# A change to a kernel

A Trainium2 kernel in raw Bass. Each change is traced through the code before it is run; then its result is given, and at the end why.

## The inputs

From the reference program:

~~~python
kernel_name = 'mk_lm_tower_d1_tok_ids1024_r4_4f51e9'
~~~

The reference program's inputs, by name, type and shape:

~~~text
x: int32 [8, 256]
L0_tok_level_emb: float32 [32, 256]
L0_attn_Wq: float32 [256, 256]
L0_attn_bq: float32 [256]
L0_attn_Wk: float32 [256, 256]
L0_attn_bk: float32 [256]
L0_attn_Wv: float32 [256, 256]
L0_attn_bv: float32 [256]
L0_attn_Wo: float32 [256, 256]
L0_attn_bo: float32 [256]
L0_attn_Er: float32 [512, 16]
L0_ffn_norm1_w: float32 [256]
L0_ffn_norm2_w: float32 [256]
L0_ffn_wq: float32 [256, 256]
L0_ffn_wk: float32 [256, 256]
L0_ffn_wv: float32 [256, 256]
L0_ffn_wo: float32 [256, 256]
L0_ffn_router_w: float32 [256, 8]
L0_ffn_sh_gate: float32 [256, 512]
L0_ffn_sh_up: float32 [256, 512]
L0_ffn_sh_down: float32 [512, 256]
L0_ffn_e_gate: float32 [8, 256, 512]
L0_ffn_e_up: float32 [8, 256, 512]
L0_ffn_e_down: float32 [8, 512, 256]
~~~

## The kernel

This version passes the check below. Parts that the changes do not touch are left out, as marked.

~~~python
import concourse.bass as bass
from concourse import mybir
from contextlib import ExitStack
F32 = mybir.dt.float32
F32R = mybir.dt.float32r
BF16 = mybir.dt.bfloat16
I32 = mybir.dt.int32
U32 = mybir.dt.uint32
ALU = mybir.AluOpType
ACT = mybir.ActivationFunctionType
AX = mybir.AxisListType
B, S, D = 8, 256, 256
T = B * S
H, DK = 16, 16
L = 32
E, F = 8, 512
P = 128
NT = T // P
DC = D // P
FC = F // P
# ... lines 21 to 28 stand in the diff
BP = 2
NPAIR = B // BP
QI = 16
STEPS = P // QI
COLS = BP * H * QI
PADV = 32
RB = 3
# ... lines 36 to 43 stand in the diff
    return [str(i) for i in range(n)]
def first(i):
    return isinstance(i, int) and i == 0
class Chain:
    def __init__(self, eng, sem):
        self.eng, self.sem, self.base, self.k, self.trip, self.per = eng, sem, 0, 0, None, 0
    def enter(self, trip, per):
        self.base, self.k, self.trip, self.per = self.base + self.k, 0, trip, per
    def leave(self, trips):
        assert self.k == self.per, self.k
        self.base, self.k, self.trip = self.base + trips * self.per, 0, None
    def __call__(self, ins, apart=None):
# ... lines 56 to 61 left out
def build_program(nc, a, outs):
    ctx = ExitStack()
    with ctx:
        def sem(name):
            return ctx.enter_context(nc.semaphore(name))
        def kept(name, shape, dt):
            return ctx.enter_context(nc.sbuf_tensor(name, shape, dt))
        g = Shared()
        g.sem = sem
        g.ps = ctx.enter_context(nc.psum_tensor("ps", [P, 8, 512], F32))
# ... lines 72 to 84 stand in the diff
        g.SG, g.SU = kept("SG", [P, DC, F], F32), kept("SU", [P, DC, F], F32)
        g.SD = kept("SD", [P, FC, D], F32)
        g.s_sw, g.s_zd = sem("shared_w"), sem("zeroed")
        g.s_ld = [sem("fa_load" + n) for n in names(RB)]
        with ExitStack() as mid:
            g.A = mid.enter_context(nc.sbuf_tensor("arena", [P, ARENA], F32))
            g.QK = g.A[0:KP + 1, 0:QK_WORDS].bitcast(BF16).rearrange("p (r k h t) -> p r k h t", r=RB, k=2, h=H)
            g.OT = mid.enter_context(nc.sbuf_tensor("OT", [P, NT, NG, P], F32))
            with ExitStack() as low:
                def lo(name, shape, dt):
                    return low.enter_context(nc.sbuf_tensor(name, shape, dt))
# ... lines 96 to 108 left out
def split(eng, do, src, rest, rest2, out):
    do(eng.tensor_copy(out[0], src))
    do(eng.tensor_tensor(rest, src, out[0], ALU.subtract))
    do(eng.tensor_copy(out[1], rest))
    do(eng.tensor_tensor(rest2, rest, out[1], ALU.subtract))
# ... lines 114 to 120 stand in the diff
    with ExitStack() as c:
        def sb(n, sh, dt):
            return c.enter_context(nc.sbuf_tensor("t_" + n, sh, dt))
        tok, tokf = sb("tok", [B, S], I32), sb("tokf", [B, S], F32)
        acc, Dl, nD, rD, zer, lev = (sb(n, [B, S], F32) for n in ("acc", "Dl", "nD", "rD", "zer", "lev"))
        sel, lvl = sb("sel", [B, B, L3], F32), sb("lvl", [L3, 1], F32)
        emb, xt, bo = sb("emb", [L, D], F32), sb("xt", [L, D], F32), sb("bo", [L, D], F32)
# ... lines 128 to 134 stand in the diff
        qkT = sb("qkT", [KP, 2, H, L], BF16)
        er, e1, e2 = sb("er", [P, 4, DK], F32), sb("e1", [P, 4, DK], F32), sb("e2", [P, 4, DK], F32)
# ... lines 137 to 142 left out
        with nc.Block() as block:
            @block.sync
            def _(sp):
                sp.dma_start(emb[:], a["emb"]).then_inc(s_in[1], 16)
                sp.dma_start(g.identF[:], a["ident"]).then_inc(s_in[4], 16)
                sp.dma_start(tok[:], a["x"]).then_inc(s_in[0], 16)
# ... lines 149 to 157 stand in the diff
            def _(act):
                for n, w in enumerate((a["WqT"], a["WkT"], a["WvT"])):
                    act.dma_start(W[:, n], w).then_inc(s_in[2], 16)
                act.dma_start(bias[:], a["bias"]).then_inc(s_in[6], 16)
                act.dma_start(bo[:], a["bo"]).then_inc(s_in[6], 16)
                copy = lambda out, in_: nc.scalar.activation(out, in_, ACT.Copy)
# ... lines 164 to 172 left out
            def _(pool):
                G = nc.gpsimd
# ... lines 175 to 177 left out
                G.tensor_tensor(mv[:, 3:4], mv[:, 2:3], half[:], ALU.pow).then_inc(s_rs, 1)
                pool.wait_ge(s_in[3], 16)
                split(G, do, er[:], e1[:], e2[:], [x[:] for x in eparts])
# ... lines 181 to 187 stand in the diff
                split(G, do, rr[:], rr1[:], rr2[:], [rparts[:, n] for n in range(3)])
# ... lines 189 to 271 left out
def level_attention(nc, g):
    sem, ps = g.sem, g.ps
    (s_evac, s_mx, s_tr, s_m, s_qp, s_qb, s_ap, s_ab, s_vp, s_vs, s_pv, s_ot, s_ms, s_apart) = (
        sem("la_" + n) for n in ("evac halfmax turned max q_made q_kept a_made a_kept "
                                 "v_made v_kept pv out init apart").split())
    s_built, s_ready, s_exp = ([sem("la_" + n + k) for k in names(2)] for n in ("built", "ready", "exp"))
    NS = 2 * STEPS
    UN = H // 2
    FIRST = ((6, 7), (2, 3))
    with ExitStack() as c:
        def sb(n, sh, dt):
            return c.enter_context(nc.sbuf_tensor("la_" + n, sh, dt))
# ... lines 284 to 290 stand in the diff
        SA, SM = (rows[:, VW + k * COLS:VW + (k + 1) * COLS].bitcast(BF16).rearrange("p (n c) -> p n c", n=2) for k in range(2))
# ... lines 292 to 295 left out
        with nc.Block() as block:
# ... lines 297 to 302 left out
            def _(pe):
                mm = nc.tensor.matmul
                def make_unit(pair, half, u, made, banks=(6, 7), kept=None):
                    kept = made + 1 if kept is None else kept
# ... lines 307 to 463 left out
GT = 2
GN = NT // GT
GC = GT * P
# ... lines 467 to 471 left out
        for grp in range(NG):
# ... lines 473 to 493 left out
    rows = g.ps[:, 0:GT].rearrange("p k (h d) -> p (k h) d", d=PADV)
# ... lines 495 to 500 left out
def head_buffers(g, c, nc, tag):
    def sb(n, sh):
        return c.enter_context(nc.sbuf_tensor(tag + n, sh, F32))
    s = Shared()
    s.OTs, s.AT, s.ATT, s.rec = sb("OTs", [P, GT, NG, P]), sb("AT", [P, GT, D]), sb("ATT", [P, DC, GC]), sb("rec", [P, GT * H])
    s.ots, s.rows, s.recip, s.at, s.att, s.attc = (g.sem(tag + n) for n in ("ots", "rows", "recip", "at", "att", "attc"))
    return s
def project(nc, g, a):
    sem, ps = g.sem, g.ps
    (s_h, s_hs, s_var, s_rs, s_x, s_ms, s_r2, s_hn, s_ht, s_htc, s_moved, s_v, s_vk, s_dv, s_half, s_apart) = (
        sem("pj_" + n) for n in "h hs var rs x ms r2 hn ht htc moved v vkept dve half apart".split())
    s_q, s_hi, s_r1, s_mi, s_lo = ([sem("pj_" + n + k) for k in "qk"] for n in ("made_", "high_", "rest_", "mid_", "low_"))
    with ExitStack() as c:
        def sb(n, sh, dt):
            return c.enter_context(nc.sbuf_tensor("pj_" + n, sh, dt))
        s = head_buffers(g, c, nc, "pj_")
        st, mv, half = sb("st", [P, GT, 6], F32), sb("mv", [P, GT, 8], F32), sb("half", [P, GT], F32)
        hn, hT = sb("hn", [P, GT, D], F32), sb("hT", [P, DC, GC], F32)
# ... lines 519 to 525 stand in the diff
            def _(sp):
# ... lines 527 to 549 stand in the diff
                nc.gpsimd.memset(half[:], -0.5).then_inc(s_half, 1)
                pool.wait_ge(s_half, 1)
                def powers(t):
                    pool.wait_ge(s_var, t + 1)
                    nc.gpsimd.tensor_tensor(mv[:, :, 3], mv[:, :, 2], half[:], ALU.pow).then_inc(s_rs, 1)
                    pool.wait_ge(s_ms, t + 1)
# ... lines 556 to 564 stand in the diff
                for n in range(2):
                    low(GN - 1, n)
            @block.tensor
            def _(pe):
                mm = nc.tensor.matmul
# ... lines 570 to 604 left out
                def trip(t, ahead):
                    if ahead:
                        pe_turn_rows(nc, pe, g, s, t + 2)
                    output(t + 1)
                    turn_normed(t)
                    if ahead:
                        pe_turn_att(nc, pe, g, s, t + 2)
                    for n in range(2):
                        query_key(t, n)
                    value(t)
# ... lines 615 to 622 left out
            def _(act):
                def copy(out, in_):
                    return nc.scalar.activation(out, in_, ACT.Copy)
                def residual(i):
                    act.wait_ge(s_h, i + 1)
                    copy(g.HS[:, bass.ds(i * GT, GT)], ps[:, 3].rearrange("p (k d) -> p k d", d=D)).then_inc(s_hs, 1)
                def turned(i):
                    act.wait_ge(s_ht, i + 1)
# ... lines 631 to 641 stand in the diff
                copy(hT[0:1, 0, 0:1], g.identF[0:1, 0:1]).then_inc(s_vk, 1)
# ... lines 643 to 646 left out
                def trip(t, ahead):
                    residual(t + 1)
                    turned(t)
                    if ahead:
                        act_keep_att(nc, act, g, s, t + 2, s_h)
                    for n in range(2):
                        high(t, n)
# ... lines 654 to 660 stand in the diff
                for n in range(2):
                    high(GN - 1, n)
# ... lines 663 to 666 left out
            def _(dve):
                V = nc.vector
# ... lines 669 to 675 stand in the diff
                        do(V.bn_stats(st[:, k], g.HS[:, bass.ds(i * GT + k, 1)].rearrange("p o d -> p (o d)")), s_apart)
                        do(V.bn_aggr(mv[:, k, 0:2], st[:, k]))
                    V.tensor_scalar(mv[:, :, 2], mv[:, :, 1], LN_EPS, None, ALU.add).then_inc(s_var, 1)
                def layer_norm(i):
                    dve.wait_ge(s_rs, i + 1)
                    do(V.tensor_tensor(mv[:, :, 6], mv[:, :, 3], mv[:, :, 3], ALU.mult))
# ... lines 682 to 688 stand in the diff
                    dve.wait_ge(s_r2, i + 1)
# ... lines 690 to 699 stand in the diff
                    dve_divide_heads(nc, dve, g, s, i)
# ... lines 701 to 705 left out
                def trip(t, ahead, fetch):
                    if ahead:
                        dve_divide_heads(nc, dve, g, s, t + 2)
                    if fetch:
                        dve_fetch_sums(nc, dve, g, s, t + 3)
                    moments(t + 1)
                    layer_norm(t + 1)
# ... lines 713 to 730 stand in the diff
        sem("fa_" + n) for n in "scores max turned minus row less exp pv out values pad".split())
    s_ld, QK = g.s_ld, g.QK
    HP = H // 2
# ... lines 734 to 740 stand in the diff
        m = sb("m", [P, 2, H, 2], BF16)
# ... lines 742 to 745 left out
        with nc.Block() as block:
            @block.sync
            def _(sp):
                for b in range(RB, B):
                    sp.wait_ge(s_lg, (b - RB + 1) * HP)
                    load_packed(g, sp, b, b % RB)
            @block.tensor
# ... lines 753 to 768 stand in the diff
                    nc.tensor.transpose(MX, m[:, b % 2, hh * H // 2:(hh + 1) * H // 2].rearrange("p h f -> p (h f)"), g.identB[:]).then_inc(s_mt, 1)
                def less_max(x):
                    b, hp = divmod(x, HP)
# ... lines 772 to 776 left out
                    if x >= 2:
                        pe.wait_ge(s_exp, x - 1)
                    for k in range(2):
                        h = 2 * hp + k
                        for jh in range(2):
# ... lines 782 to 812 stand in the diff
                do(nc.gpsimd.memset(Vs[:, :, :, :, DK:PADV], 0.0))
# ... lines 814 to 822 left out
            def _(act):
# ... lines 824 to 838 left out
                for x in range(PAIRS):
                    act.wait_ge(s_lg, x + 1)
                    y = x // 2
                    if x % 2 == 0 and y >= 2:
                        act.wait_ge(s_pv, y - 1)
                    nc.scalar.activation(PT[:, y % 2, 2 * (x % 2):2 * (x % 2) + 2], ps[:, 2 + 2 * (x % 2):4 + 2 * (x % 2)].rearrange("p k (j i) -> p k j i", j=2),
# ... lines 845 to 851 stand in the diff
# ... lines 852 to 856 left out
def route(nc, g, a):
    sem, ps = g.sem, g.ps
    (s_in, s_h, s_x2, s_var, s_r2, s_hn, s_ht, s_htc, s_h2, s_lg, s_lgk, s_dv, s_half, s_kept, s_apart) = (
        sem("rt_" + n) for n in "in h x2 var r2 hn ht htc h2 logits lkept dve half kept apart".split())
    with ExitStack() as c:
        def sb(n, sh, dt):
            return c.enter_context(nc.sbuf_tensor("rt_" + n, sh, dt))
        s = head_buffers(g, c, nc, "rt_")
        st, mv, half = sb("st", [P, GT, 6], F32), sb("mv", [P, GT, 6], F32), sb("half", [P, GT], F32)
        X2, hn, hT = sb("X2", [P, GT, D], F32), sb("hn", [P, GT, D], F32), sb("hT", [P, DC, GC], F32)
        w2, W, rw = sb("w2", [P, D], F32), sb("W", [P, DC, D], F32), sb("rw", [P, DC, E], F32)
        with nc.Block() as block:
# ... lines 869 to 876 left out
            def _(pool):
                nc.gpsimd.memset(half[:], -0.5).then_inc(s_half, 1)
                pool.wait_ge(s_half, 1)
                with pool.Fori(0, GN) as t:
# ... lines 881 to 887 stand in the diff
# ... lines 888 to 914 left out
                def trip(t, ahead):
                    if ahead:
                        pe_turn_rows(nc, pe, g, s, t + 2)
                    output(t + 1)
                    turn_normed(t)
                    if ahead:
                        pe_turn_att(nc, pe, g, s, t + 2)
                    logits(t)
# ... lines 923 to 943 left out
            def _(dve):
                V = nc.vector
                do = Chain(dve, s_dv)
                def moments(i):
# ... lines 948 to 954 stand in the diff
                        do(V.bn_aggr(mv[:, k, 0:2], st[:, k]))
# ... lines 956 to 978 left out
                def trip(t, ahead, fetch):
                    if ahead:
                        dve_divide_heads(nc, dve, g, s, t + 2)
                    if fetch:
                        dve_fetch_sums(nc, dve, g, s, t + 3)
                    moments(t + 1)
                    rms_norm(t + 1)
                    keep_logits(t)
# ... lines 987 to 993 left out
def experts(nc, g, a, outs):
# ... lines 995 to 1008 stand in the diff
            return c.enter_context(nc.sbuf_tensor("ex_" + n, sh, dt))
        WG, WU, WD = sb("WG", [P, E, DC, F], F32), sb("WU", [P, E, DC, F], F32), sb("WD", [P, E, FC, D], F32)
        SG, SU, SD = g.SG, g.SU, g.SD
# ... lines 1012 to 1032 stand in the diff
                        sp.dma_start(o[:, e], a[i][e].rearrange("(c p) f -> p c f", p=P)).then_inc(s_w, 16)
# ... lines 1034 to 1055 stand in the diff
                for t in range(NT):
# ... lines 1057 to 1070 stand in the diff
                def up(tg, fs):
# ... lines 1072 to 1079 left out
                def down(tg):
# ... lines 1081 to 1146 left out
            def _(act):
# ... lines 1148 to 1158 left out
                def rows_gate(s, n):
                    act.wait_ge(s_xT, s + 1)
                    A(xT[:, n], ps[:, 6, 0:D].rearrange("p (c i) -> p c i", c=DC), ACT.Copy).then_inc(s_xTc, 1)
                    act.wait_ge(s_g, s + 1)
                    A(sl[:, n], ps[:, n], ACT.Silu).then_inc(s_si, 1)
                rows_gate(0, 0)
# ... lines 1165 to 1173 stand in the diff
                do = Chain(dve, s_dv)
                def acc(tg):
# ... lines 1176 to 1183 stand in the diff
                def largest(f):
                    for t in range(f * NT // FC, (f + 1) * NT // FC):
                        do(V.max(v8[:, t], g.LG[:, t]))
                        do(V.max_index(ix[:, t], v8[:, t], g.LG[:, t]))
# ... lines 1188 to 1194 stand in the diff
                    V.memset(ones[:], 1.0).then_inc(s_m, 1)
# ... lines 1196 to 1202 left out
                    V.tensor_tensor(ed[:], p[:, :, 2], p[:, :, 1], ALU.subtract).then_inc(s_dd, 1)
                    dve.wait_ge(s_ee, 1)
# ... lines 1205 to 1210 stand in the diff
                    do(V.tensor_tensor_scan(flat(run), flat(tot), zer[:], 0.0, ALU.add, ALU.add))
# ... lines 1212 to 1222 left out
                    for n in range(2):
# ... lines 1224 to 1234 stand in the diff
                        dve.wait_ge(s_sil, n + 1)
                        if tg:
                            dve.wait_ge(s_y, tg)
# ... lines 1238 to 1245 left out
                def hidden(s, n):
                    dve.wait_ge(s_u, s + 1)
                    dve.wait_ge(s_si, s + 1)
                    V.tensor_tensor(hd[:, n], ps[:, 2 + n], sl[:, n], ALU.mult).then_inc(s_h, 1)
# ... lines 1250 to 1276 stand in the diff
    from concourse.bass_utils import run_bass_kernel_spmd
    def given(name):
        return np.asarray(inputs[name])
    def rows(w):
        return np.ascontiguousarray(w.reshape(DC, P, -1).transpose(1, 0, 2))
    sel = np.zeros((B, B, L3), np.float32)
    sel[np.arange(B), np.arange(B)] = 1
# ... lines 1284 to 1290 stand in the diff
        ident=np.eye(P, dtype=np.float32), bo=np.ascontiguousarray(np.broadcast_to(given("L0_attn_bo"), (L, D))),
        bias=np.ascontiguousarray(np.broadcast_to(np.stack([given("L0_attn_b" + k) for k in "qkv"]), (L, 3, D))),
        w1=np.ascontiguousarray(np.broadcast_to(given("L0_ffn_norm1_w"), (P, D))),
# ... lines 1294 to 1297 left out
        rw=rows(given("L0_ffn_router_w")),
# ... lines 1299 to 1305 stand in the diff
~~~

## The check

Each version is built for the chip and then run in the instruction-level simulator with its race detector on. The run must end, and the outputs must be finite and agree with the reference within bounds. A version can fail by a data race, a semaphore race, a deadlock, NaN or inf, wrong values, a read of memory that it has not written, or a refusal by the build. The simulator fills memory that was never written with NaN and refuses most reads of bytes that still belong to an earlier tile.

## Change 1, to the kernel above

~~~diff
--- before.py
+++ after.py
@@ -21,8 +21,8 @@
 QK_SCALE = 1.0 / DK ** 0.5
 EMB_SCALE = 0.15
 LN_EPS, RMS_EPS = 1e-5, 1e-6
-LEFT = (0, 0, 1, 0, 2, 1)
-RIGHT = (0, 1, 0, 2, 0, 1)
+LEFT = (0, 1, 2, 0, 1, 0)
+RIGHT = (0, 0, 0, 1, 1, 2)
 SLOTS = len(LEFT)
 KP = SLOTS * DK
 L3 = 3 * L
@@ -36,8 +36,9 @@
 ARENA = 4 * H * S
 QK_WORDS = RB * H * S
 SLOTS_X = (2 * T + E * (P - 1)) // P
-RING = 4
 NG = H // 4
+PAY = 4
+DX = D + PAY
 class Shared:
     pass
 def names(n):
@@ -72,13 +73,12 @@
         g.identF = kept("identF", [P, P], F32)
         g.identB = kept("identB", [P, P], BF16)
         g.negIB = kept("negIB", [P, P], BF16)
-        g.xs = nc.dram_tensor("expert_in", [SLOTS_X * P, D], F32, kind="Internal").ap()
-        g.ys = nc.dram_tensor("expert_out", [SLOTS_X * P, D], F32, kind="Internal").ap()
+        g.xs = nc.dram_tensor("expert_in", [SLOTS_X * P, DX], F32, kind="Internal").ap()
         g.qd = nc.dram_tensor("qk_parts", [2, B, 3, D, S], BF16, kind="Internal").ap()
         g.HS = kept("HS", [P, NT, D], F32)
         g.V2 = kept("V2", [P, NT, H, DK], F32)
         g.H2T = g.V2[:].rearrange("p t h d -> p (t h d)").rearrange("p (c t) -> p c t", c=DC)
-        g.XS = kept("XS", [P, NT, D], F32)
+        g.XS = kept("XS", [P, NT, DX], F32)
         g.pick = kept("pick", [P, 2, NT, E], F32)
         g.share = kept("share", [P, NT, 2], F32)
         g.LG = kept("LG", [P, NT, E], F32)
@@ -114,7 +114,7 @@
     do(eng.tensor_copy(out[2], rest2))
 def tables(nc, g, a):
     sem, ps = g.sem, g.ps
-    s_in = [sem("in_" + n) for n in ("tok", "tab", "w", "er", "id", "wo", "bias")]
+    s_in = [sem("in_" + n) for n in ("tok", "tab", "w", "er", "id", "wo", "bias", "dump")]
     s_dve, s_act, s_pool = sem("tab_dve"), sem("tab_act"), sem("tab_pool")
     s_lv, s_lvp, s_ln, s_xt, s_xtc, s_proj, s_sp, s_qkT, s_qkTc, s_ac, s_er, s_erT, s_idb, s_rs, s_zero = (
         sem("tab_" + n) for n in "levels levelsB norm xT xTc proj split qkT qkTc ac er erT idb rstd zero".split())
@@ -128,7 +128,8 @@
         st, mv, half = sb("st", [L, 6], F32), sb("mv", [L, 4], F32), sb("half", [L, 1], F32)
         xT = sb("xT", [P, DC, L], F32)
         W = g.A[:, 0:3 * DC * D].rearrange("p (n c d) -> p n c d", n=3, c=DC)
-        zfill = g.SG[:].rearrange("p c f -> p (c f)")[:, 0:3 * D]
+        zfill = g.SG[:].rearrange("p c f -> p (c f)")[:, 0:3 * DX]
+        dump = sb("dump", [P, 3], F32)
         bias, tab, r1, r2 = (g.A[0:L, (6 + 3 * k) * D:(9 + 3 * k) * D].rearrange("p (n d) -> p n d", n=3) for k in range(4))
         parts = [sb("part" + i, [L, 3, D], BF16) for i in names(3)]
         KT = sb("KT", [L, H, KP], BF16)
@@ -149,9 +150,10 @@
                 sp.dma_start(sel[:], a["sel"]).then_inc(s_in[0], 16)
                 sp.dma_start(lvl[:], a["lvl"]).then_inc(s_in[0], 16)
                 sp.dma_start(er[:], a["er"]).then_inc(s_in[3], 16)
+                sp.dma_start(dump[:], a["dump"]).then_inc(s_in[7], 16)
                 sp.dma_start(g.WoT[:], a["WoT"]).then_inc(s_in[5], 16)
                 sp.wait_ge(s_zero, 1)
-                sp.dma_start(g.xs.rearrange("(n p r) d -> p n (r d)", r=3, p=P), zfill.unsqueeze(1).to_broadcast([P, SLOTS_X // 3, 3 * D])
+                sp.dma_start(g.xs.rearrange("(n p r) d -> p n (r d)", r=3, p=P), zfill.unsqueeze(1).to_broadcast([P, SLOTS_X // 3, 3 * DX])
                              ).then_inc(g.s_zd, 16)
                 sp.wait_ge(s_in[5], 16)
             @block.scalar
@@ -181,7 +183,9 @@
                 for n in range(SLOTS):
                     do(G.tensor_copy(EP[:, :, n], eparts[RIGHT[n]][:]))
                 G.memset(half[:], -0.5).then_inc(s_er, 1)
-                G.memset(zfill, 0.0).then_inc(s_zero, 1)
+                do(G.memset(zfill, 0.0))
+                pool.wait_ge(s_in[7], 16)
+                G.tensor_copy(zfill.rearrange("p (r d) -> p r d", r=3)[:, :, D], dump[:]).then_inc(s_zero, 1)
                 pool.wait_ge(s_in[6], 32)
                 pool.wait_ge(s_ln, 2)
                 do(G.tensor_tensor(rr[:], emb[:], bo[:], ALU.add))
@@ -284,7 +288,7 @@
         def flat(x, pattern):
             return x[:].rearrange(pattern)
         QB = flat(g.V2, "p t h d -> p (t h d)").bitcast(BF16)[0:KP].rearrange("p (f b h i) -> p f b h i", f=2, b=BP, h=H)
-        AQ = flat(g.XS, "p t d -> p (t d)").bitcast(BF16)[0:L3].rearrange("p (f b h i) -> p f b h i", f=2, b=BP, h=H)
+        AQ = flat(g.XS, "p t d -> p (t d)")[:, 0:NT * D].bitcast(BF16)[0:L3].rearrange("p (f b h i) -> p f b h i", f=2, b=BP, h=H)
         rows = flat(g.HS, "p t d -> p (t d)")
         VW = BP * 2 * H * PADV
         Vs = rows[:, 0:VW].rearrange("p (b j h d) -> p b j h d", b=BP, j=2, h=H)
@@ -519,7 +523,7 @@
         w1 = sb("w1", [P, D], F32)
         W = sb("W", [P, 3, DC, D], F32)
         r1 = sb("r1", [P, 2, DC * GC], F32)
-        parts = sb("parts", [P, 2, 3, DC * GC], BF16)
+        parts = g.A[:, QK_WORDS:QK_WORDS + 6 * DC * GC].bitcast(BF16).rearrange("p (r k a x) -> p r k a x", r=2, k=2, a=3)
         qd = g.qd.rearrange("k b a (m p) t -> k p b (a m) t", p=P)
         with nc.Block() as block:
             @block.sync
@@ -527,23 +531,12 @@
                 sp.dma_start(w1[:], a["w1"]).then_inc(s_moved, 16)
                 for n, w in enumerate((a["wq"], a["wk"], a["wv"])):
                     sp.dma_start(W[:, n], w).then_inc(s_moved, 16)
-                def store(t):
+                def store(t, r):
                     for k in range(2):
                         sp.wait_ge(s_lo[k], t + 1)
-                        sp.dma_start(qd[k, :, bass.ds(t, 1)], parts[:, k].rearrange("p a (m t) -> p (a m) t", m=DC).unsqueeze(1)).then_inc(s_moved, 16)
-                for t in range(2):
-                    store(t)
-                for b in range(RB):
-                    sp.wait_ge(s_moved, 64 + (b + 2) * 32)
-                    if b == 0:
-                        load_packed(g, sp, 0, 0)
-                        store(2)
-                    elif b == 1:
-                        load_packed(g, sp, 1, 1)
-                        store(3)
-                load_packed(g, sp, 2, 2)
-                with sp.Fori(4, GN) as t:
-                    store(t)
+                        sp.dma_start(qd[k, :, bass.ds(t, 1)], parts[:, r, k].rearrange("p a (m t) -> p (a m) t", m=DC).unsqueeze(1)).then_inc(s_moved, 16)
+                for t in range(GN):
+                    store(t, t % 2)
                 sp.wait_ge(s_moved, 64 + GN * 32)
             @block.gpsimd
             def _(pool):
@@ -556,9 +549,9 @@
                     nc.gpsimd.tensor_tensor(mv[:, :, 5], mv[:, :, 4], half[:], ALU.pow).then_inc(s_r2, 1)
                 def low(i, n):
                     pool.wait_ge(s_mi[n], i + 1)
-                    nc.gpsimd.tensor_tensor(parts[:, n, 2], r1[:, n], parts[:, n, 1], ALU.subtract).then_inc(s_lo[n], 1)
+                    nc.gpsimd.tensor_tensor(parts[:, i % 2, n, 2], r1[:, n], parts[:, i % 2, n, 1], ALU.subtract).then_inc(s_lo[n], 1)
                 powers(0)
-                with pool.Fori(0, GN - 1) as t:
+                for t in range(GN - 1):
                     powers(t + 1)
                     for n in range(2):
                         low(t, n)
@@ -631,11 +624,12 @@
                     copy(hT[:], ps[:, 4].rearrange("p (c t) -> p c t", c=DC)).then_inc(s_htc, 1)
                 def high(i, n):
                     act.wait_ge(s_q[n], i + 1)
-                    act.wait_ge(s_moved, i * 32 + 64)
-                    copy(parts[:, n, 0], ps[:, 5 + n]).then_inc(s_hi[n], 1)
+                    if i >= 2:
+                        act.wait_ge(s_moved, (i - 1) * 32 + 64)
+                    copy(parts[:, i % 2, n, 0], ps[:, 5 + n]).then_inc(s_hi[n], 1)
                 def mid(i, n):
                     act.wait_ge(s_r1[n], i + 2)
-                    copy(parts[:, n, 1], r1[:, n]).then_inc(s_mi[n], 1)
+                    copy(parts[:, i % 2, n, 1], r1[:, n]).then_inc(s_mi[n], 1)
                 def value(i):
                     act.wait_ge(s_v, i + 1)
                     copy(g.V2[:, bass.ds(i * GT, GT)], ps[:, 7].rearrange("p (k h d) -> p k h d", h=H, d=DK)).then_inc(s_vk, 1)
@@ -654,7 +648,9 @@
                     mid(t, 0)
                     value(t)
                     mid(t, 1)
-                with act.Fori(0, GN - 2) as t:
+                    if 2 <= t < 2 + RB:
+                        load_packed(g, act, t - 2, t - 2)
+                for t in range(GN - 2):
                     trip(t, True)
                 trip(GN - 2, False)
                 turned(GN - 1)
@@ -669,7 +665,7 @@
                 do = Chain(dve, s_dv)
                 def rest(i, n):
                     dve.wait_ge(s_hi[n], i + 1)
-                    V.tensor_tensor(r1[:, n], ps[:, 5 + n], parts[:, n, 0], ALU.subtract).then_inc(s_r1[n], 1)
+                    V.tensor_tensor(r1[:, n], ps[:, 5 + n], parts[:, i % 2, n, 0], ALU.subtract).then_inc(s_r1[n], 1)
                 def moments(i):
                     dve.wait_ge(s_hs, i + 1)
                     for k in range(GT):
@@ -682,7 +678,7 @@
                     do(V.tensor_tensor(mv[:, :, 6], mv[:, :, 6], mv[:, :, 1], ALU.mult))
                     V.tensor_scalar(mv[:, :, 4], mv[:, :, 6], RMS_EPS, None, ALU.add).then_inc(s_ms, 1)
                     for k in range(GT):
-                        V.tensor_scalar(g.XS[:, bass.ds(i * GT + k, 1)], g.HS[:, bass.ds(i * GT + k, 1)], mv[:, k, 0:1], mv[:, k, 3:4],
+                        V.tensor_scalar(g.XS[:, bass.ds(i * GT + k, 1), 0:D], g.HS[:, bass.ds(i * GT + k, 1)], mv[:, k, 0:1], mv[:, k, 3:4],
                                         ALU.subtract, ALU.mult).then_inc(s_x, 1)
                 def rms_norm(i):
                     dve.wait_ge(s_x, i * GT + GT)
@@ -690,10 +686,10 @@
                     if not first(i):
                         dve.wait_ge(s_ht, i)
                     for k in range(GT):
-                        V.scalar_tensor_tensor(hn[:, k:k + 1], g.XS[:, bass.ds(i * GT + k, 1)], mv[:, k, 5:6], w1[:].unsqueeze(1),
+                        V.scalar_tensor_tensor(hn[:, k:k + 1], g.XS[:, bass.ds(i * GT + k, 1), 0:D], mv[:, k, 5:6], w1[:].unsqueeze(1),
                                                ALU.mult, ALU.mult).then_inc(s_hn, 1)
                 for n in range(2):
-                    V.memset(parts[0:1, n, 0, 0:1], 0.0).then_inc(s_r1[n], 1)
+                    V.memset(r1[0:1, n, 0:1], 0.0).then_inc(s_r1[n], 1)
                     dve.wait_ge(s_r1[n], 1)
                 dve_fetch_sums(nc, dve, g, s, 0)
                 for i in range(2):
@@ -713,18 +709,19 @@
                     rest(t, 0)
                     rms_norm(t + 1)
                     rest(t, 1)
-                with dve.Fori(0, GN - 3) as t:
-                    do.enter(t, 2 + 2 * GT)
+                for t in range(GN - 3):
                     trip(t, True, True)
-                do.leave(GN - 3)
                 trip(GN - 3, True, False)
                 trip(GN - 2, False, False)
                 for n in range(2):
                     rest(GN - 1, n)
-def load_packed(g, sp, b, ring):
-    for k, side in enumerate((LEFT, RIGHT)):
-        for n in range(SLOTS):
-            sp.dma_start(g.QK[n * DK:(n + 1) * DK, ring, k], g.qd[k, b, side[n]].rearrange("(d h) t -> d h t", h=H)).then_inc(g.s_ld[ring], 16)
+def load_packed(g, eng, b, ring):
+    rows = lambda k, a, n: g.qd[k, b, a:a + n].rearrange("a (d h) t -> (a d) h t", h=H)
+    for at, n in ((0, 3), (3, 2), (5, 1)):
+        to = slice(at * DK, (at + n) * DK)
+        eng.dma_start(g.QK[to, ring, 0], rows(0, 0, n)).then_inc(g.s_ld[ring], 16)
+        same = g.qd[1, b, RIGHT[at]:RIGHT[at] + 1].rearrange("a (d h) t -> a d (h t)", h=H).to_broadcast([n, DK, H * S])
+        eng.dma_start(g.QK[to, ring, 1], same).then_inc(g.s_ld[ring], 16)
 def full_attention(nc, g):
     sem, ps = g.sem, g.ps
     (s_sc, s_max, s_mt, s_mtc, s_row, s_lg, s_exp, s_pv, s_ot, s_vs, s_pad) = (
@@ -734,7 +731,7 @@
     PAIRS = B * HP
     HALF = HP // 2
     LEAD = HP
-    LOADED = 2 * SLOTS * 16
+    LOADED = 2 * 3 * 16
     with ExitStack() as c:
         def sb(n, sh, dt):
             return c.enter_context(nc.sbuf_tensor("fa_" + n, sh, dt))
@@ -753,16 +750,15 @@
             def _(pe):
                 mm = nc.tensor.matmul
                 def scores(x):
-                    b, hp = divmod(x, HP)
-                    if hp == 0:
+                    b, h = divmod(x, H)
+                    if h == 0:
                         pe.wait_ge(s_ld[b % RB], (b // RB + 1) * LOADED)
-                    for h in (2 * hp, 2 * hp + 1):
-                        if b * H + h >= 2:
-                            pe.wait_ge(s_max, b * H + h - 1)
-                        for half in range(2):
-                            last = mm(ps[:, h % 2, half * S:(half + 1) * S], QK[0:KP, b % RB, 0, h, half * P:(half + 1) * P], QK[0:KP, b % RB, 1, h],
-                                      start=True, stop=True)
-                        last.then_inc(s_sc, 1)
+                    if x >= 2:
+                        pe.wait_ge(s_max, x - 1)
+                    for half in range(2):
+                        last = mm(ps[:, h % 2, half * S:(half + 1) * S], QK[0:KP, b % RB, 0, h, half * P:(half + 1) * P], QK[0:KP, b % RB, 1, h],
+                                  start=True, stop=True)
+                    last.then_inc(s_sc, 1)
                 def turn_max(q):
                     b, hh = divmod(q, 2)
                     pe.wait_ge(s_max, (q + 1) * H // 2)
@@ -782,31 +778,36 @@
                             last = mm(ps[:, 2 + 2 * (x % 2) + k, jh * S:(jh + 1) * S], QK[:, b % RB, 1, h, jh * P:(jh + 1) * P], QK[:, b % RB, 0, h],
                                       start=True, stop=True)
                     last.then_inc(s_lg, 1)
-                def weigh(y):
+                def weigh(y, jhs):
                     b, grp = divmod(y, NG)
-                    if grp == 0:
-                        pe.wait_ge(s_vs, b + 1)
-                    pe.wait_ge(s_exp, 2 * y + 2)
-                    if y % 2 == 0 and y:
-                        pe.wait_ge(s_ot, y // 2)
-                    for jh in range(2):
+                    if jhs[0] == 0:
+                        if grp == 0:
+                            pe.wait_ge(s_vs, b + 1)
+                        pe.wait_ge(s_exp, 2 * y + 2)
+                        if y % 2 == 0 and y:
+                            pe.wait_ge(s_ot, y // 2)
+                    for jh in jhs:
                         for k in range(4):
                             last = mm(ps[32 * k:32 * k + PADV, 6, (y % 2) * S:(y % 2 + 1) * S],
                                       Vs[:, b % 2, jh, 4 * grp + k], PT[:, y % 2, k, jh], start=jh == 0, stop=jh == 1, skip_group_check=True)
-                    last.then_inc(s_pv, 1)
-                for x in range(LEAD):
+                    if jhs[-1] == 1:
+                        last.then_inc(s_pv, 1)
+                for x in range(2 * LEAD):
                     scores(x)
-                    if x == HALF:
+                    if x == H // 2 + 1:
                         turn_max(0)
                 for x in range(PAIRS):
+                    ahead = 2 * (x + LEAD)
+                    if ahead < B * H:
+                        scores(ahead)
                     less_max(x)
-                    if x + LEAD < PAIRS:
-                        scores(x + LEAD)
+                    if ahead < B * H:
+                        scores(ahead + 1)
                     if x % HALF == 0 and x // HALF + 1 < 2 * B:
                         turn_max(x // HALF + 1)
-                    if x % 2 == 0 and x:
-                        weigh(x // 2 - 1)
-                weigh(PAIRS // 2 - 1)
+                    if x >= 2:
+                        weigh(x // 2 - 1, (x % 2,))
+                weigh(PAIRS // 2 - 1, (0, 1))
             @block.gpsimd
             def _(pool):
                 do = Chain(pool, s_pad)
@@ -845,7 +846,7 @@
                                          ACT.Exp, scale=QK_SCALE).then_inc(s_exp, 1)
                     if x % HALF == 0 and x // HALF + 1 < 2 * B:
                         max_row(x // HALF + 1)
-                    if x % 4 == 0 and x:
+                    if x % 4 == 1 and x >= 5:
                         keep_out(x // 4 - 1)
                 keep_out(PAIRS // 4 - 1)
             @block.vector
@@ -881,7 +882,7 @@
                     pool.wait_ge(s_var, t + 1)
                     nc.gpsimd.tensor_tensor(mv[:, :, 4], mv[:, :, 3], half[:], ALU.pow).then_inc(s_r2, 1)
                     pool.wait_ge(s_hn, t * GT + GT)
-                    nc.gpsimd.tensor_copy(g.XS[:, bass.ds(t * GT, GT)], hn[:]).then_inc(s_kept, 1)
+                    nc.gpsimd.tensor_copy(g.XS[:, bass.ds(t * GT, GT), 0:D], hn[:]).then_inc(s_kept, 1)
             @block.tensor
             def _(pe):
                 mm = nc.tensor.matmul
@@ -948,7 +949,7 @@
                     dve.wait_ge(s_h, i + 1)
                     if not first(i):
                         dve.wait_ge(s_hn, i * GT)
-                    V.tensor_tensor(X2[:], ps[:, 3].rearrange("p (k d) -> p k d", d=D), g.XS[:, bass.ds(i * GT, GT)], ALU.add).then_inc(s_x2, 1)
+                    V.tensor_tensor(X2[:], ps[:, 3].rearrange("p (k d) -> p k d", d=D), g.XS[:, bass.ds(i * GT, GT), 0:D], ALU.add).then_inc(s_x2, 1)
                     dve.wait_ge(s_x2, i + 1)
                     for k in range(GT):
                         do(V.bn_stats(st[:, k], X2[:, k]), s_apart)
@@ -995,14 +996,12 @@
     sem, ps = g.sem, g.ps
     (s_hid, s_sil, s_act_, s_y, s_acc, s_out, s_c, s_m, s_cnt, s_dv, s_pos, s_sc) = (
         sem("ex_" + n) for n in "hidden silu act y acc out consts member count dve places scattered".split())
-    (s_xT, s_xTc, s_g, s_u, s_si, s_h, s_hT, s_hTc, s_yd, s_yk, s_fin) = (
-        sem("slot_" + n) for n in "xT xTc gate up silu hid hidT hidTc down ykept sum".split())
+    (s_xT, s_xTc, s_g, s_u, s_si, s_h, s_hT, s_hTc, s_yd, s_yk, s_pay, s_apart) = (
+        sem("slot_" + n) for n in "xT xTc gate up silu hid hidT hidTc down ykept payload apart".split())
     s_d, s_e, s_dd, s_ee = (sem("top_" + n) for n in "diff exp diff2 exp2".split())
     s_w = sem("ex_w")
     s_x = [sem("slot_x" + n) for n in names(2)]
-    s_yst = [sem("slot_stored" + n) for n in names(2)]
-    s_ga = [sem("pick" + n) for n in names(RING)]
-    s_o = [sem("out" + n) for n in names(2)]
+    s_add = [sem("slot_added" + n) for n in names(2)]
     NS = SLOTS_X
     with ExitStack() as c:
         def sb(n, sh, dt):
@@ -1012,21 +1011,21 @@
         sil, hidS = sb("sil", [P, 2, 512], F32), sb("hidS", [P, FC, 512], F32)
         v8, ix, es = sb("v8", [P, NT, E], F32), sb("ix", [P, NT, E], U32), sb("es", [P, NT, E], F32)
         fx, p, ed, iota = sb("fx", [P, NT, 2], F32), sb("p", [P, NT, 4], F32), sb("ed", [P, NT], F32), sb("iota", [P, E], F32)
-        before, ones, place, tile_no = sb("before", [P, P], F32), sb("ones", [P, P], BF16), sb("place", [P, E, NT], F32), sb("tile_no", [1, NS, E], F32)
+        before, ones, place, tile_no = sb("before", [P, P], F32), sb("ones", [P, P], BF16), sb("place", [P, E, NT], F32), sb("tile_no", [P, NS, E], F32)
         befB, mem = sb("befB", [P, P], BF16), sb("mem", [P, E, NT], BF16)
         tot, run, cnt, base = sb("tot", [P, E, NT], F32), sb("run", [P, E, NT], F32), sb("cnt", [P, E], F32), sb("base", [P, E], F32)
         zer, tl, incl, cmp_ = sb("zer", [P, E * NT], F32), sb("tl", [P, E], F32), sb("incl", [P, E], F32), sb("cmp", [P, E, NT], F32)
         pos, pp, pf, pidx = sb("pos", [P, E, NT], F32), sb("pp", [P, NT, E], F32), sb("pf", [P, 2, NT], F32), sb("pidx", [P, 2, NT], U32)
-        ce, ef, eid = sb("ce", [1, NS, E], F32), sb("ef", [1, NS], F32), sb("eid", [1, NS], I32)
-        XR, xT = sb("XR", [P, 2, D], F32), sb("xT", [P, 2, DC, P], F32)
+        ce, ef, eo, eid = sb("ce", [P, NS, E], F32), sb("ef", [P, NS], F32), sb("eo", [1, NS], F32), sb("eid", [1, NS], I32)
+        ids = sb("ids", [P, NT], F32)
+        XR, xT = sb("XR", [P, 2, DX], F32), sb("xT", [P, 2, DC, P], F32)
         sl, hd, hT, Y = sb("sl", [P, 2, F], F32), sb("hd", [P, 2, F], F32), sb("hT", [P, 2, FC, P], F32), sb("Y", [P, 2, D], F32)
-        O = sb("O", [P, 2, D], F32)
-        G = hidS[:].rearrange("p r (n d) -> p r n d", n=2)
-        ov = outs.rearrange("(t p) d -> t p d", p=P)
+        part, wt, row, to = sb("part", [P, 2, 2], F32), sb("wt", [P, 2], F32), sb("row", [P, 2], F32), sb("to", [P, 2], U32)
+        ov = outs[0:T].rearrange("(t p) d -> p t d", p=P)
         with nc.Block() as block:
             @block.sync
             def _(sp):
-                for o, i in ((before, "before"), (place, "place"), (tile_no, "tile_no"), (iota, "iota")):
+                for o, i in ((before, "before"), (place, "place"), (tile_no, "tile_no"), (iota, "iota"), (ids, "ids")):
                     sp.dma_start(o[:], a[i]).then_inc(s_c, 16)
                 for e in range(E):
                     for o, i in ((WG, "e_gate"), (WU, "e_up"), (WD, "e_down")):
@@ -1034,22 +1033,17 @@
                 sp.wait_ge(s_sc, NT * 2 * 16)
                 for n in range(2):
                     sp.dma_start(XR[:, n], g.xs[n * P:(n + 1) * P]).then_inc(s_x[n], 16)
+                for tg in range(4):
+                    sp.wait_ge(s_acc, tg + 1)
+                    sp.dma_start(ov[:, 4 * tg:4 * tg + 4], g.HS[:, 4 * tg:4 * tg + 4]).then_inc(s_out, 16)
                 def load_slot(s, n):
                     sp.wait_ge(s_xT, s - 1)
+                    sp.wait_ge(s_pay, s - 1)
                     sp.dma_start(XR[:, n], g.xs[bass.ds(s * P, P)]).then_inc(s_x[n], 16)
-                def store_slot(s, n):
-                    sp.wait_ge(s_yk, s + 2)
-                    sp.dma_start(g.ys[bass.ds(s * P, P)], Y[:, n]).then_inc(s_yst[n], 16)
                 load_slot(2, 0)
                 with sp.Fori(0, NS // 2 - 1) as t:
                     load_slot(2 * t + 3, 1)
-                    store_slot(2 * t, 0)
                     load_slot(2 * t + 4, 0)
-                    store_slot(2 * t + 1, 1)
-                for k in range(NS - 3, NS):
-                    store_slot(k, k % 2)
-                for n in range(2):
-                    sp.wait_ge(s_o[n], NT // 2 * 16)
             @block.gpsimd
             def _(pool):
                 pool.wait_ge(s_pos, 1)
@@ -1057,14 +1051,20 @@
                     for n in range(2):
                         nc.gpsimd.indirect_dma_start(out=g.xs, out_offset=bass.IndirectOffsetOnAxis(ap=pidx[:, n, t:t + 1], axis=0),
                                                      in_=g.XS[:, t], in_offset=None).then_inc(s_sc, 16)
+                def add_slot(s, n, before):
+                    if not first(s):
+                        pool.wait_ge(s_add[1 - n], before)
+                    pool.wait_ge(s_yk, s + 2)
+                    pool.sem_inc(s_apart)
+                    nc.gpsimd.indirect_dma_start(out=outs, out_offset=bass.IndirectOffsetOnAxis(ap=to[:, n:n + 1], axis=0),
+                                                 in_=Y[:, n], in_offset=None, compute_op=ALU.add).then_inc(s_add[n], 16)
+                pool.wait_ge(s_out, 64)
+                add_slot(0, 0, 0)
+                with pool.Fori(0, NS // 2) as t:
+                    add_slot(2 * t + 1, 1, t * 16 + 16)
+                    add_slot(2 * t + 2, 0, t * 16 + 16)
                 for n in range(2):
-                    pool.wait_ge(s_yst[n], (NS - n + 1) // 2 * 16 + 16)
-                for t in range(NT):
-                    if t >= RING:
-                        pool.wait_ge(s_fin, 2 * (t - RING + 1))
-                    for n in range(2):
-                        nc.gpsimd.indirect_dma_start(out=G[:, t % RING, n], out_offset=None, in_=g.ys,
-                                                     in_offset=bass.IndirectOffsetOnAxis(ap=pidx[:, n, t:t + 1], axis=0)).then_inc(s_ga[t % RING], 16)
+                    pool.wait_ge(s_add[n], (NS + 1 - n) // 2 * 16)
             @block.tensor
             def _(pe):
                 mm = nc.tensor.matmul
@@ -1165,9 +1165,6 @@
                 with act.Fori(0, NS // 2) as t:
                     rows_gate(2 * t + 1, 1)
                     rows_gate(2 * t + 2, 0)
-                for t in range(NT):
-                    act.wait_ge(s_fin, 2 * t + 2)
-                    act.dma_start(ov[t], O[:, t % 2]).then_inc(s_o[t % 2], 16)
             @block.vector
             def _(dve):
                 V = nc.vector
@@ -1176,8 +1173,6 @@
                     dve.wait_ge(s_y, tg + 1)
                     V.tensor_tensor(g.HS[:, 4 * tg:4 * tg + 4], ps[:, 4:6].rearrange("p a (k d) -> p (a k) d", d=D),
                                     g.HS[:, 4 * tg:4 * tg + 4], ALU.add).then_inc(s_acc, 1)
-                for n in range(2):
-                    V.memset(Y[0:1, n, 0:1], 0.0).then_inc(s_yst[n], 16)
                 V.memset(sl[0:1, 0, 0:1], 0.0).then_inc(s_yk, 1)
                 flat = lambda x: x[:].rearrange("p e t -> p (e t)")
                 per_e = lambda x: x[:].unsqueeze(2).to_broadcast([P, E, NT])
@@ -1188,7 +1183,7 @@
                 def picks():
                     V.tensor_tensor(es[:], v8[:], v8[:, :, 0:1].to_broadcast([P, NT, E]), ALU.subtract).then_inc(s_d, 1)
                     do(V.tensor_copy(fx[:], ix[:, :, 0:2]))
-                    dve.wait_ge(s_c, 64)
+                    dve.wait_ge(s_c, 80)
                     for n in range(2):
                         do(V.tensor_tensor(g.pick[:, n], iota[:].unsqueeze(1).to_broadcast([P, NT, E]),
                                            fx[:, :, n:n + 1].to_broadcast([P, NT, E]), ALU.is_equal))
@@ -1205,6 +1200,9 @@
                     do(V.tensor_scalar(p[:, :, 3], ed[:], 1.0, None, ALU.add))
                     do(V.reciprocal(g.share[:, :, 0], p[:, :, 3]))
                     do(V.tensor_tensor(g.share[:, :, 1], g.share[:, :, 0], ed[:], ALU.mult))
+                    do(V.tensor_copy(g.XS[:, :, D], ids[:]))
+                    do(V.tensor_copy(g.XS[:, :, D + 1], fx[:, :, 0]))
+                    do(V.tensor_copy(g.XS[:, :, D + 2:D + 4], g.share[:]))
                 def places():
                     dve.wait_ge(s_cnt, 1)
                     do(V.tensor_copy(flat(tot), ps[:, 7, P:2 * P]))
@@ -1224,11 +1222,11 @@
                         do(V.tensor_tensor(pp[:], pos[:].rearrange("p e t -> p t e"), g.pick[:, n], ALU.mult))
                         do(V.reduce_sum(pf[:, n], pp[:], AX.X))
                     V.tensor_copy(pidx[:], pf[:]).then_inc(s_pos, 1)
-                    do(V.tensor_tensor(ce[:], tile_no[:], incl[0:1].unsqueeze(1).to_broadcast([1, NS, E]), ALU.is_ge))
+                    do(V.tensor_tensor(ce[:], tile_no[:], incl[:].unsqueeze(1).to_broadcast([P, NS, E]), ALU.is_ge))
                     do(V.reduce_sum(ef[:], ce[:], AX.X))
                     do(V.tensor_scalar(ef[:], ef[:], float(E - 1), None, ALU.min))
-                    do(V.tensor_scalar(ef[:], ef[:], float(DC * F), None, ALU.mult))
-                    V.tensor_copy(eid[:], ef[:]).then_inc(s_pos, 1)
+                    do(V.tensor_scalar(eo[:], ef[0:1], float(DC * F), None, ALU.mult))
+                    V.tensor_copy(eid[:], eo[:]).then_inc(s_pos, 1)
                 for tg in range(4):
                     for f in range(FC):
                         n = tg * FC + f
@@ -1250,27 +1248,40 @@
                 def keep_turned(s, n):
                     dve.wait_ge(s_hT, s + 1)
                     V.tensor_copy(hT[:, n].rearrange("p f i -> p (f i)"), ps[:, 4]).then_inc(s_hTc, 1)
-                def keep_y(s, n, stored):
+                def payload(s, n, loaded):
+                    dve.wait_ge(s_x[n], loaded)
+                    own = ef[:, bass.ds(s, 1)]
+                    V.scalar_tensor_tensor(part[:, n, 0:1], XR[:, n, D + 1:D + 2], own, XR[:, n, D + 2:D + 3], ALU.is_equal, ALU.mult)
+                    do(V.scalar_tensor_tensor(part[:, n, 1:2], XR[:, n, D + 1:D + 2], own, XR[:, n, D + 3:D + 4], ALU.not_equal, ALU.mult))
+                    V.tensor_copy(row[:, n:n + 1], XR[:, n, D:D + 1]).then_inc(s_pay, 1)
+                    do(V.tensor_tensor(wt[:, n:n + 1], part[:, n, 0:1], part[:, n, 1:2], ALU.add))
+                def keep_y(s, n, added):
+                    if not first(added):
+                        dve.wait_ge(s_add[n], added)
+                    do(V.tensor_copy(to[:, n:n + 1], row[:, n:n + 1]))
                     dve.wait_ge(s_yd, s + 1)
-                    dve.wait_ge(s_yst[n], stored)
-                    V.tensor_copy(Y[:, n], ps[:, 5, 0:D]).then_inc(s_yk, 1)
+                    V.tensor_scalar(Y[:, n], ps[:, 5, 0:D], wt[:, n:n + 1], None, ALU.mult).then_inc(s_yk, 1)
                 hidden(0, 0)
-                with dve.Fori(0, NS // 2) as t:
+                payload(0, 0, 16)
+                payload(1, 1, 16)
+                def trip(t, more):
                     keep_turned(2 * t, 0)
                     hidden(2 * t + 1, 1)
-                    keep_y(2 * t, 0, t * 16 + 16)
+                    keep_y(2 * t, 0, t * 16)
+                    payload(2 * t + 2, 0, t * 16 + 32)
                     keep_turned(2 * t + 1, 1)
                     hidden(2 * t + 2, 0)
-                    keep_y(2 * t + 1, 1, t * 16 + 16)
+                    keep_y(2 * t + 1, 1, t * 16)
+                    if more:
+                        payload(2 * t + 3, 1, t * 16 + 32)
+                trip(0, True)
+                with dve.Fori(1, NS // 2 - 1) as t:
+                    do.enter(t - 1, 6)
+                    trip(t, True)
+                do.leave(NS // 2 - 2)
+                trip(NS // 2 - 1, False)
                 keep_turned(NS - 1, 0)
-                keep_y(NS - 1, 0, NS // 2 * 16 + 16)
-                for t in range(NT):
-                    dve.wait_ge(s_ga[t % RING], (t // RING + 1) * 32)
-                    if t >= 2:
-                        dve.wait_ge(s_o[t % 2], t // 2 * 16)
-                    V.scalar_tensor_tensor(O[:, t % 2], G[:, t % RING, 0], g.share[:, t, 0:1], g.HS[:, t], ALU.mult, ALU.add).then_inc(s_fin, 1)
-                    dve.wait_ge(s_fin, 2 * t + 1)
-                    V.scalar_tensor_tensor(O[:, t % 2], G[:, t % RING, 1], g.share[:, t, 1:2], O[:, t % 2], ALU.mult, ALU.add).then_inc(s_fin, 1)
+                keep_y(NS - 1, 0, NS // 2 * 16)
 def kernel(**inputs):
     import numpy as np
     import concourse.bacc as bacc
@@ -1284,7 +1295,9 @@
     arrays = dict(
         before=np.triu(np.ones((P, P), np.float32), 1),
         place=np.ascontiguousarray(np.broadcast_to(P * np.arange(NT, dtype=np.float32), (P, E, NT))),
-        tile_no=np.repeat(np.arange(SLOTS_X, dtype=np.float32), E).reshape(1, SLOTS_X, E),
+        tile_no=np.ascontiguousarray(np.broadcast_to(np.repeat(np.arange(SLOTS_X, dtype=np.float32), E).reshape(1, SLOTS_X, E), (P, SLOTS_X, E))),
+        ids=np.arange(T, dtype=np.float32).reshape(NT, P).T.copy(),
+        dump=(T + np.arange(3 * P, dtype=np.float32) % P).reshape(P, 3).copy(),
         x=given("x"), sel=sel, lvl=(np.arange(L3) % L).astype(np.float32)[:, None].copy(),
         iota=np.ascontiguousarray(np.broadcast_to(np.arange(E, dtype=np.float32), (P, E))),
         er=np.ascontiguousarray(given("L0_attn_Er")[::-1].reshape(4, P, DK).transpose(1, 0, 2)), emb=given("L0_tok_level_emb"),
@@ -1299,7 +1312,7 @@
         **{k: given("L0_ffn_" + k) for k in ("sh_gate", "sh_up", "sh_down", "e_gate", "e_up", "e_down")})
     nc = bacc.Bacc("TRN2", target_bir_lowering=False, num_devices=1)
     aps = {n: nc.dram_tensor("in_" + n, v.shape, mybir.dt.from_np(v.dtype), kind="ExternalInput").ap() for n, v in arrays.items()}
-    out = nc.dram_tensor("out", [T, D], F32, kind="ExternalOutput").ap()
+    out = nc.dram_tensor("out", [T + P, D], F32, kind="ExternalOutput").ap()
     build_program(nc, aps, out)
     r = run_bass_kernel_spmd(nc, [{"in_" + n: v for n, v in arrays.items()}], core_ids=[0])
-    return r.results[0]["out"].reshape(B, S, D)
+    return r.results[0]["out"][:T].reshape(B, S, D)
~~~

### Trace

1. The hunks in order.
- LEFT/RIGHT are reordered; RING goes; PAY=4 and DX=260.
- `g.xs` and `g.XS` widen to DX; `g.ys` goes.
- `tables`: a new `dump` buffer, `s_in[7]`, and a wider zfill with column D filled from dump.
- `level_attention`: AQ is cut to the first NT*D words of XS.
- `project`: `parts` moves into the arena and is doubled by i%2; SP stores lose their `s_moved` waits; `high` waits for one store fewer; `load_packed` moves to ACT; loops are unrolled.
- `load_packed`: 6 DMAs, LOADED=96.
- `full_attention`: scores go per head, weigh is split in jh halves, `keep_out` moves.
- `route`: XS slices 0:D.
- `experts`: payload columns, weighted Y, and an accumulating scatter into `out` in place of ys and the gathers.
- Host: new arrays, `out` with T+P rows.

2. LEFT/RIGHT. At 0, 3 and 5 with n 3, 2 and 1, LEFT rows are parts 0-2, 0-1 and 0, and RIGHT is constant at 0, 1 and 2. Merging (a d) holds because the step of a is D*S = 16*H*S. The destination QK[to, ring, 1] is [48,16,256] and `same` is [3,16,4096]: equal element counts but different shapes. The Trainium skill does not say whether the builder accepts that; it stays a small open risk.

3. Arena. QK_WORDS = 3*16*256 = 12288 and parts take 6*2*256 = 3072 words, ending at 15360 of 16384. As bf16 that is 6144 = 2*2*3*512. It is disjoint from QK.

4. zfill and dump. The memset is chained by `do`, then `pool.wait_ge(s_in[7], 16)`, then the copy raises `s_zero`. Values T+(3p+r)%128 at row n*384+3p+r are distinct within any 128-row slot, so no scatter repeats an index. Closed.

5. `full_attention`. turn_max(0) after score 9 needs 8 maxima; turn_max(1) at x=0 needs 16, with 0..17 issued. At x=4 it needs 24, with up to 25 issued. weigh(0) finishes at x=3, and exp 4 wants s_pv 1. `keep_out(0)` at ACT x=5 needs s_pv 2, from PE x=5, which needs s_exp 4; exp 5 is behind no output wait. weigh(2) at x=6 needs s_ot 1. No cycle appears.

6. `experts` counts. NS = 5112//128 = 39. add_slot(2t+1,1) waits s_add[0] at (t+1)*16, covering slots 0..2t. add_slot(2t+2,0) waits s_add[1] at (t+1)*16. The accumulates are strictly serial. The last waits are 320 and 304, for 20 even and 19 odd slots.
- payload(2t+2) waits t*16+32, that is t+2 loads on s_x[0].
- The Chain has 2 `do` in keep_y and 4 in payload per trip, matching `per` 6 over 17 trips.
- `s_out` is waited at its full 64.
- Dump rows T.. of `out` are accumulated onto without an earlier write; the result is cut to [:T], so this is a possible complaint only.

7. `project`, the stores. Do waits on `s_moved` still name particular DMAs? Before, `high(i)` waited for `i * 32 + 64`, everything issued up to then, because store(i) cannot start until `low(i)`. Now it is `act.wait_ge(s_moved, (i - 1) * 32 + 64)`, and SP runs `for t in range(GN): store(t, t % 2)` with only `s_lo` waits.
For i=2: the value is 96, meant as 64 for weights plus store(0). Before high(2,0), ACT has issued mid(1,0) and mid(1,1). Pool then does low(1,0) and low(1,1), raising s_lo to 2, and SP issues store(1,0) and store(1,1). These need nothing from store(0)'s completion: high(1) has no `s_moved` wait.
So four DMAs on one semaphore may be in flight. 64 + 16 from store(0,k=0) + 16 from store(1,k=0) gives 96 while store(0,k=1) still reads parts[:,0,1].
The Trainium skill's DMA page says exactly this: two DMAs in flight on one semaphore let a wait pass before the earlier has landed, and completion is not FIFO per issuing engine. The same happens at i=5 (192: stores 0..3 meant, store 4 in flight) and i=7 (256, store 6 in flight).

8. What hangs on that wait. high(2,1) overwrites parts[:,0,1,0], which store(0,1) may still read. `load_packed(g, act, 0, 0)` at t=2 reads g.qd for b=0 relying on the same 96. Neither has another wait behind it.

9. r1, single-buffered. Does rest(i,n) still come after Pool's low(i-1,n)? Formerly store(i-1) enforced it through `s_moved`. For i up to 6, DVE's layer_norm(i+1) waits s_rs i+2 from powers(i+1), which Pool issues after low(i-1), so it closes.
For i=7, the last Pool result seen by DVE is powers(7), issued before low(6). rest(7,n) waits s_hi 8; high(7) waits only 256, stores 0..5. No printed wait orders low(6,n)'s read of r1[:,n] before rest(7,n)'s write. PE's query_key waits are left out, so an order through them is not visible. This is a second fault, a data race at the tail.

10. Weighing. The semaphore fault of step 7 is met first, at high(2), and rests on the count alone: different stores can satisfy 96, 128 and so on. The r1 race of step 9 comes later, at i=7, and would be the first report if same-queue DMAs were held to complete in order. The shape in step 2 and the dump rows in step 6 are lesser risks. The forecast is a semaphore race on `s_moved` in `project`, with a data race on r1 as the runner-up.

Verdict before the run: it fails with a semaphore race (chance of passing: 13 in 100).

### Result

The version failed with a semaphore race.

~~~text
SemaphoreRace: Activation (I-2505) waits for semaphore $161 pj_moved >= 96, which can be met by SP (I-2184) (incremented it to 80), SP (I-2186) (incremented it to 96) and also by SP (I-2188) (incremented it to 112), SP (I-2190) (incremented it to 128): on hardware the wait may pass after either.
~~~

## Why change 1 failed

Another version passed the same check. Against the failing version:

~~~diff
--- before.py
+++ after.py
@@ -514,6 +514,7 @@
     (s_h, s_hs, s_var, s_rs, s_x, s_ms, s_r2, s_hn, s_ht, s_htc, s_moved, s_v, s_vk, s_dv, s_half, s_apart) = (
         sem("pj_" + n) for n in "h hs var rs x ms r2 hn ht htc moved v vkept dve half apart".split())
     s_q, s_hi, s_r1, s_mi, s_lo = ([sem("pj_" + n + k) for k in "qk"] for n in ("made_", "high_", "rest_", "mid_", "low_"))
+    s_st = [sem("pj_stored" + n) for n in names(2)]
     with ExitStack() as c:
         def sb(n, sh, dt):
             return c.enter_context(nc.sbuf_tensor("pj_" + n, sh, dt))
@@ -534,10 +535,11 @@
                 def store(t, r):
                     for k in range(2):
                         sp.wait_ge(s_lo[k], t + 1)
-                        sp.dma_start(qd[k, :, bass.ds(t, 1)], parts[:, r, k].rearrange("p a (m t) -> p (a m) t", m=DC).unsqueeze(1)).then_inc(s_moved, 16)
+                        sp.dma_start(qd[k, :, bass.ds(t, 1)], parts[:, r, k].rearrange("p a (m t) -> p (a m) t", m=DC).unsqueeze(1)).then_inc(s_st[r], 16)
                 for t in range(GN):
                     store(t, t % 2)
-                sp.wait_ge(s_moved, 64 + GN * 32)
+                for r in range(2):
+                    sp.wait_ge(s_st[r], GN // 2 * 32)
             @block.gpsimd
             def _(pool):
                 nc.gpsimd.memset(half[:], -0.5).then_inc(s_half, 1)
@@ -625,7 +627,7 @@
                 def high(i, n):
                     act.wait_ge(s_q[n], i + 1)
                     if i >= 2:
-                        act.wait_ge(s_moved, (i - 1) * 32 + 64)
+                        act.wait_ge(s_st[i % 2], i // 2 * 32)
                     copy(parts[:, i % 2, n, 0], ps[:, 5 + n]).then_inc(s_hi[n], 1)
                 def mid(i, n):
                     act.wait_ge(s_r1[n], i + 2)
@@ -665,6 +667,8 @@
                 do = Chain(dve, s_dv)
                 def rest(i, n):
                     dve.wait_ge(s_hi[n], i + 1)
+                    if i:
+                        dve.wait_ge(s_lo[n], i)
                     V.tensor_tensor(r1[:, n], ps[:, 5 + n], parts[:, i % 2, n, 0], ALU.subtract).then_inc(s_r1[n], 1)
                 def moments(i):
                     dve.wait_ge(s_hs, i + 1)
~~~

`store` raises one semaphore, `s_moved`, by 16 per DMA. Four weight loads bring it to 64; the stores of t=0 and t=1 add 16 four times, giving the message's 80, 96, 112 and 128.

`high` at i=2 waits `(i - 1) * 32 + 64` = 96, meant as both stores of t=0. The diff removed the wait that `high` had at i=1 (formerly 96), and SP has no wait on `s_moved` between the stores of t=0 and those of t=1, nor had it before. Both stores of t=1 can therefore be in flight, and any two of the four can supply 32. The passing kernel waited `i * 32 + 64`: every store issued so far, since store i needs low(i), which follows high(i).

The repair raises `s_st[r]` by parity and waits `act.wait_ge(s_st[i % 2], i // 2 * 32)`. The next store on that semaphore, store i, needs mid(i), which ACT issues after both high(i, n). Each wait again demands every increment issued, so it cures the fault.

The deciding rule is in the message and in the Trainium skill's DMA page: with two DMAs in flight on one semaphore, a wait can pass before the earlier has landed. A chip can be harmed (not run): high(2, n) may overwrite `parts` still being read, and `load_packed(g, act, 0, 0)` may read `g.qd` too early.

The trace in hindsight. Step 7 decided it: "four DMAs on one semaphore may be in flight", with 96 for i=2, exactly the message's wait and increments. Its further values, 192 at i=5 and 256 at i=7, recount correctly.

Step 9 named a second fault, low(6, n) against rest(7, n) on `r1`. No run shows it, and the query_key lines are left out. The passing version does not have it: `dve.wait_ge(s_lo[n], i)` orders the two. Step 5's s_pv 2 rests on the left-out body of `keep_out`.

The pass settles step 2's doubt about unequal shapes in `load_packed` and step 6's about dump rows, for the build and simulator only.

To carry over. When double-buffering lets a later DMA start before an earlier one is waited for, check that each wait on a shared DMA semaphore still demands every increment that can have been issued, save those ordered after the increments it counts. Also look for other buffers, such as `r1` here, that the old stricter wait protected in passing.
